# A change to a kernel

A Trainium2 kernel in Tile for eight cores. Each change is traced through the code before it is run; then its result is given, and at the end why.

## The inputs

From the reference program:

~~~python
kernel_name = 'mk_decoder_preln_d1_seqx_r8_758483'
~~~

The reference program's inputs, by name, type and shape, before any split over the cores:

~~~text
x: bfloat16 [16, 56, 128]
ctx_768: bfloat16 [16, 1500, 96]
L0_attn_W_qkv: bfloat16 [128, 384]
L0_attn_b_qkv: bfloat16 [384]
L0_attn_W_out: bfloat16 [128, 128]
L0_attn_b_out: bfloat16 [128]
L0_xattn_Wq: bfloat16 [128, 1024]
L0_xattn_Wkv: bfloat16 [96, 2048]
L0_xattn_Wproj: bfloat16 [1024, 128]
L0_xattn_bproj: bfloat16 [128]
L0_ffn_gate_w: bfloat16 [8, 128]
L0_ffn_ln_gamma: bfloat16 [128]
L0_ffn_ln_beta: bfloat16 [128]
L0_ffn_fc1s: bfloat16 [8, 512, 128]
L0_ffn_b1s: bfloat16 [8, 512]
L0_ffn_fc2s: bfloat16 [8, 128, 512]
L0_ffn_b2s: bfloat16 [8, 128]
~~~

## The kernel

This version passes the check below.

~~~python
import numpy as np
import ml_dtypes
import concourse.bass as bass
from concourse import mybir
F32 = mybir.dt.float32
BF = mybir.dt.bfloat16
FH = mybir.dt.float16
ALU = mybir.AluOpType
ACTF = mybir.ActivationFunctionType
AX = mybir.AxisListType
ENG = mybir.EngineType
EPS = 1e-5
ALL = [list(range(8))]
TIE = 2.0 ** -37
LO, HI = 1e-25, 1e18
def input_shard_spec():
    m = ("core_a", "core_b", "hbm")
    return {
        "x": (m, None, None),
        "ctx_768": (m, None, None),
        "L0_xattn_Wq": (None, m),
        "L0_xattn_Wproj": (m, None),
        "L0_ffn_fc1s": (m, None, None),
        "L0_ffn_fc2s": (m, None, None),
        "L0_ffn_b1s": (m, None),
    }
def _consts():
    p = np.arange(128)
    c = np.zeros((128, 16), np.float32)
    for j in range(4):
        c[:, j] = ((p // 8) % 4 == j)
    c[:, 4] = p < 127
    c[:, 5] = p == 127
    c[:, 6] = p % 64 < 56
    q = p % 64
    for e in range(8):
        c[:, 8 + e] = ((q < 24) & (q % 8 == e)) * 1.0 - ((q >= 32) & (q < 56) & ((q - 32) % 8 == e)) + ((q >= 56) & (q < 60))
    t = np.arange(896)
    idx = np.stack([-(t // 128) * 128 * TIE, -(t % 128) * TIE]).astype(ml_dtypes.bfloat16)
    own = np.zeros((8, 128, 128), np.float32)
    for r in range(8):
        i = 112 * r + np.where(p < 64, np.minimum(p, 55), 56 + np.minimum(p - 64, 55))
        for h in (0, 64):
            own[r, h:h + 24], own[r, h + 56:h + 58] = 1, 1
            own[r, h + 58], own[r, h + 59] = (i // 128) * 128 * TIE, (i % 128) * TIE
    own = own.astype(ml_dtypes.bfloat16)
    eo = np.zeros((128, 2, 56), np.float16)
    for b in range(2):
        for s in range(56):
            eo[64 * b + s, s % 2, 28 * b + s // 2] = 1
    return c, idx, own, eo
def kernel(tc, ins, outs):
    nc = tc.nc
    V, S, G, T, SY = nc.vector, nc.scalar, nc.gpsimd, nc.tensor, nc.sync
    out = outs[0]
    ins = {k: v[tuple(slice(None) for _ in v.shape)] for k, v in ins.items()}
    cnp, inp, onp, enp = _consts()
    ctab = nc.inline_tensor(cnp, name="ctab")
    itab = nc.inline_tensor(inp, name="itab")
    otab = nc.inline_tensor(onp, name="otab")
    etab = nc.inline_tensor(enp.reshape(128, 112), name="etab")
    with tc.sbuf_pool(name="sb", bufs=1) as sb, tc.psum_pool(name="ps", bufs=1) as ps, \
            tc.manual_schedule(engines={ENG.PE, ENG.DVE, ENG.Activation, ENG.SP, ENG.Pool}):
        def t(shape, dt, name, tag=None, bufs=None):
            return sb.tile(shape, dt, name=name, tag=tag or name, bufs=bufs or 1)
        def psS(name, shape=(128, 2, 512), dt=F32):
            return ps.tile(list(shape), dt, name=name, tag="S", bufs=2)
        def psO(i, name, shape=(128, 512), dt=F32):
            return ps.tile(list(shape), dt, name=name, tag=f"O{i}", bufs=1)
        def psM(shape, dt, name):
            return ps.tile(shape, dt, name=name, tag="M", bufs=2)
        def gather(dst, src):
            with tc.collective(replica_groups=ALL, shared_outs=[dst], sems=1) as cc:
                (rv,) = cc.sems
                cc.remote_dma_broadcast_einops(dst, src, remote_sem=rv, repeat="R p f -> S p R f")
                cc.wait_inc(rv, 16, acquire=[dst])
        xs = t([128, 128], BF, "xs")
        xflat = ins["x"].rearrange("b s d -> (b s) d")
        V.memset(xs[96:128, :], 0.0)
        wz = t([128, 512], BF, "wz")
        V.memset(wz[:], 0.0)
        def warm(dst, n, cols=512):
            for _ in range(n):
                T.matmul(dst[:, 0:cols], lhsT=wz[:, 0:128], rhs=wz[:, 0:cols], start=True, stop=True)
        SY.dma_start(xs[0:64, :], xflat[0:64])
        S.dma_start(xs[64:120, :], xflat[56:112])
        cst = t([128, 16], F32, "cst")
        SY.dma_start(cst[:], ctab[:, :])
        wqkv = t([128, 384], BF, "wqkv")
        S.dma_start(wqkv[:], ins["L0_attn_W_qkv"][:, :])
        wq2 = t([128, 128], BF, "wq2")
        SY.dma_start(wq2[:], ins["L0_xattn_Wq"][:, :])
        wp2 = t([128, 128], BF, "wp2")
        SY.dma_start(wp2[:], ins["L0_xattn_Wproj"][:, :])
        S.preload_act_table(ACTF.Exp)
        ident = t([128, 128], BF, "ident")
        V.memset(ident[:], 1.0)
        rows = t([3, 128], BF, "rows")
        rowp = t([1, 256], BF, "rowp")
        G.affine_select(out=ident[:], in_=ident[:], pattern=[[-1, 128]], compare_op=ALU.is_equal, fill=0.0, base=0, channel_multiplier=1)
        G.dma_start(rows[:], ins["L0_attn_b_qkv"].rearrange("(a b) -> a b", a=3))
        y1 = [t([125, 12, 97], BF, f"y{b}") for b in range(2)]
        G.memset(y1[0][:, :, 96:97], 1.0)
        G.memset(y1[1][:, :, 96:97], 1.0)
        P1 = t([128, 904], BF, "P1")
        G.memset(P1[:, 896:904], 1.0)
        pid = G.partition_id()
        identf = t([128, 128], F32, "identf")
        G.tensor_copy(identf[:], ident[:])
        identh = t([128, 128], FH, "identh")
        mhalf = t([128, 1], F32, "mhalf")
        V.memset(mhalf[:], -0.5)
        onesf = t([128, 128], BF, "onesf")
        G.memset(onesf[:], 1.0)
        ones1 = t([1, 128], BF, "ones1")
        V.memset(ones1[:], 1.0)
        v9 = t([128, 16, 9], FH, "v9")
        V.memset(v9[:], 0.0)
        V.memset(v9[0:56, :, 8:9], 1.0)
        V.memset(v9[64:120, :, 8:9], 1.0)
        oT = t([96, 16, 2, 64], FH, "oT")
        V.memset(oT[:, :, :, 56:64], 0.0)
        V.tensor_copy(identh[:], ident[:])
        wout = t([128, 128], BF, "wout")
        ysrc = [ins["ctx_768"][b].rearrange("(p t) c -> p t c", t=12) for b in range(2)]
        SY.dma_start(y1[0][0:112, :, 0:96], ysrc[0][0:112])
        SY.dma_start(y1[0][112:125, :, 0:96], ysrc[0][112:125])
        SY.dma_start(wout[:], ins["L0_attn_W_out"][:, :])
        f1 = t([128, 4, 128], BF, "f1")
        SY.dma_start(f1[:], ins["L0_ffn_fc1s"][0].rearrange("(c p) d -> p c d", p=128))
        f2 = t([128, 512], BF, "f2")
        SY.dma_start(f2[:], ins["L0_ffn_fc2s"][0])
        g8 = t([8, 128], BF, "g8")
        SY.dma_start(g8[:], ins["L0_ffn_gate_w"][:, :])
        rows2 = t([2, 128], BF, "rows2")
        SY.dma_start(rows2[0:1, :], ins["L0_ffn_ln_gamma"].unsqueeze(0))
        SY.dma_start(rows2[1:2, :], ins["L0_ffn_ln_beta"].unsqueeze(0))
        SY.dma_start(y1[1][0:112, :, 0:96], ysrc[1][0:112])
        SY.dma_start(y1[1][112:125, :, 0:96], ysrc[1][112:125])
        b1r = t([128, 512], BF, "b1r")
        SY.dma_start(b1r[:], ins["L0_ffn_b1s"][0].partition_broadcast(128))
        wk2 = t([96, 128], BF, "wk2")
        wv2 = t([96, 128], BF, "wv2")
        G.dma_start(wk2[:], ins["L0_xattn_Wkv"][:, bass.ds(pid * 128, 128)])
        def norm(src, tag, mid=None):
            st = t([128, 6], F32, tag + "st")
            mv = t([128, 2], F32, tag + "mv")
            ve = t([128, 1], F32, tag + "ve")
            rs = t([128, 1], F32, tag + "rs")
            V.bn_stats(st[:], src)
            V.bn_aggr(mv[:], st[:])
            V.tensor_scalar(ve[:], mv[:, 1:2], EPS, None, op0=ALU.add)
            G.tensor_tensor(rs[:], ve[:], mhalf[:], ALU.pow)
            if mid is not None:
                mid()
            xn = t([128, 128], FH, tag + "xn")
            V.tensor_scalar(xn[:], src, mv[:, 0:1], rs[:], op0=ALU.subtract, op1=ALU.mult)
            return xn
        xn = norm(xs[:], "l1")
        G.dma_start(wv2[:], ins["L0_xattn_Wkv"][:, bass.ds(pid * 128 + 1024, 128)])
        G.dma_start(rowp[:, 0:128], ins["L0_attn_b_out"].unsqueeze(0))
        G.dma_start(rowp[:, 128:256], ins["L0_xattn_bproj"].unsqueeze(0))
        w0 = psS("w0")[:, 0, :]
        warm(w0, 8)
        warm(w0, 1, 256)
        pr = psS("pr", (128, 3), BF)
        T.transpose(pr[:], rows[:], ident[0:3, 0:3])
        cols = t([128, 5], F32, "cols")
        S.copy(cols[:, 0:3], pr[:])
        cq = t([128, 1], F32, "cq")
        S.activation(cq[:], cols[:, 0:1], ACTF.Copy, scale=cst[:, 3:4])
        pt = psM([128, 128], FH, "pt1")
        T.transpose(pt[:], xn[:], identh[:])
        xnT = t([128, 128], FH, "xnT")
        V.tensor_copy(xnT[:], pt[:])
        warm(w0, 1, 256)
        pq_ = psM([128, 128], F32, "pq_")
        T.matmul(pq_[:], lhsT=wqkv[:, 0:128], rhs=xnT[:], start=True, stop=True)
        pk_ = psO(0, "pk_", (128, 128))
        T.matmul(pk_[:], lhsT=wqkv[:, 128:256], rhs=xnT[:], start=True, stop=True)
        pq2 = psO(1, "pq2", (128, 128))
        T.matmul(pq2[:], lhsT=wqkv[:, 0:128], rhs=xnT[:], start=True, stop=True)
        pv = psM([128, 128], F32, "pv")
        T.matmul(pv[:], lhsT=xnT[:], rhs=wqkv[:, 256:384], start=True, stop=True)
        qm = t([128, 3, 128], FH, "qm")
        qm3 = t([128, 128], FH, "qm3")
        kT = t([128, 128], FH, "kT")
        V.scalar_tensor_tensor(out=qm[:], in0=pq_[:].unsqueeze(1).to_broadcast([128, 3, 128]), scalar=cols[:, 0:1],
                               in1=cst[:, 0:3].unsqueeze(2).to_broadcast([128, 3, 128]), op0=ALU.add, op1=ALU.mult)
        S.activation(kT[:], pk_[:], ACTF.Identity, bias=cols[:, 1:2])
        S.activation(qm3[:], pq2[:], ACTF.Identity, scale=cst[:, 3:4], bias=cq[:])
        V.tensor_scalar(v9[:, :, 0:8], pv[:].rearrange("p (h d) -> p h d", d=8), cst[:, 6:7], None, op0=ALU.mult)
        warm(w0, 3)
        for half in range(2):
            s1 = psS(f"s1{half}")
            for g2 in range(2):
                g = half * 2 + g2
                gr = slice(32 * g, 32 * g + 32)
                for b in range(2):
                    T.matmul(s1[64 * b:64 * b + 64, g2, 0:168].rearrange("p (j q) -> p j q", j=3),
                             lhsT=kT[gr, 64 * b:64 * b + 64], rhs=qm[gr, :, 64 * b:64 * b + 56], start=True, stop=True)
                    T.matmul(s1[64 * b:64 * b + 64, g2, 168:224],
                             lhsT=kT[gr, 64 * b:64 * b + 64], rhs=qm3[gr, 64 * b:64 * b + 56], start=True, stop=True)
            S.activation(P1[:, half * 448:half * 448 + 448].rearrange("p (g c) -> p g c", g=2), s1[:, :, 0:224], ACTF.Exp)
        w1 = psO(1, "w1")
        warm(w1, 3)
        o1 = psM([128, 16, 9], F32, "o1")
        for h in range(16):
            for b in range(2):
                T.matmul(o1[64 * b:64 * b + 64, h, :], lhsT=P1[64 * b:64 * b + 64, h * 56:h * 56 + 64],
                         rhs=v9[64 * b:64 * b + 64, h, :], start=True, stop=True)
        gm = t([8, 1], F32, "gm")
        gc = t([8, 128], F32, "gc")
        gT = t([128, 8], F32, "gT")
        py0 = psS("py0", (96, 2, 8, 128), BF)
        def y0t(lo, hi):
            for k in range(lo, hi):
                T.transpose(py0[:, k // 6, k % 6, 0:125], y1[0][:, k, 0:96], ident[0:125, 0:125])
        pw = psM([128, 320], BF, "pw")
        T.transpose(pw[:, 0:128], wq2[:], ident[:])
        T.transpose(pw[:, 128:224], wk2[:], ident[0:96, 0:96])
        T.transpose(pw[:, 224:320], wv2[:], ident[0:96, 0:96])
        wT = t([128, 320], BF, "wT")
        S.copy(wT[:], pw[:])
        y0t(0, 4)
        warm(w1, 1)
        rcall = t([128, 30], F32, "rcall")
        rc1 = rcall[:, 0:16]
        V.reciprocal(rc1, o1[:, :, 8])
        on1 = t([128, 16, 8], FH, "on1")
        V.tensor_tensor(on1[:], o1[:, :, 0:8], rc1.unsqueeze(2).to_broadcast([128, 16, 8]), ALU.mult)
        pam = [psO(i, f"pam{i}") for i in range(2)]
        aw = t([128, 2, 96], FH, "aw")
        mw = t([96, 2, 128], FH, "mw")
        for i in range(2):
            r = slice(64 * i, 64 * i + 64)
            T.matmul(pam[i][:, 0:96], lhsT=wT[r, 0:128], rhs=wT[r, 128:224], start=True, stop=True)
            S.copy(aw[:, i, :], pam[i][:, 0:96])
        awa = t([128, 8, 192], FH, "awa")
        mwa = t([96, 8, 256], FH, "mwa")
        gather(awa[:], aw[:].rearrange("p a c -> p (a c)"))
        V.reduce_sum(gm[:], g8[:], axis=AX.X)
        V.tensor_scalar(gc[:], g8[:], 128.0, gm[:], op0=ALU.mult, op1=ALU.subtract)
        pa = psM([128, 128], FH, "pa")
        T.transpose(pa[:], on1[:].rearrange("p h d -> p (h d)"), identh[:])
        aT = t([128, 128], FH, "aT")
        V.tensor_scalar(aT[:], pa[:], cols[:, 2:3], float(1.0 / np.sqrt(128.0)), op0=ALU.add, op1=ALU.mult)
        y0t(4, 8)
        po = psM([128, 128], F32, "po")
        T.matmul(po[:], lhsT=ones1[:], rhs=rowp[:, 0:128], start=True, stop=False)
        T.matmul(po[:], lhsT=aT[:], rhs=wout[:], start=False, stop=True)
        x1 = t([128, 128], F32, "x1")
        V.tensor_tensor(x1[:], po[:], xs[:], ALU.add)
        y0t(8, 12)
        pgx = psM([128, 512], F32, "pgx")
        pgc = pgx[:, 0:8]
        T.transpose(pgc, gc[:], identf[0:8, 0:8])
        S.mul(gT[:], pgc, 1.0 / 128.0)
        for i in range(2):
            r = slice(64 * i, 64 * i + 64)
            T.matmul(pam[i][0:96, 128:256], lhsT=wT[r, 224:320], rhs=wp2[r, :], start=True, stop=True)
        yT = [t([97, 12, 128], BF, f"yT{b}") for b in range(2)]
        for i in range(2):
            S.copy(mw[:, i, :], pam[i][0:96, 128:256])
        S.copy(yT[0][0:96, :, 0:125].rearrange("p (a k) c -> p a k c", a=2), py0[:, :, 0:6, 0:125])
        C1 = t([128, 128], FH, "C1")
        G.affine_select(out=C1[:], in_=ident[:], pattern=[[0, 128]], compare_op=ALU.not_equal, fill=-1.0, base=-127, channel_multiplier=1)
        warm(pgx[:, 128:512], 1, 384)
        def mid():
            py = psO(0, "py10", (96, 6, 128), BF)
            for k in range(6):
                T.transpose(py[:, k, 0:125], y1[1][:, k, 0:96], ident[0:125, 0:125])
            V.tensor_copy(yT[1][0:96, 0:6, 0:125], py[:, :, 0:125])
        xn2 = norm(x1[:], "l2", mid)
        gather(mwa[:], mw[:].rearrange("p a c -> p (a c)"))
        pr2 = psM([128, 2], BF, "pr2")
        T.transpose(pr2[:], rows2[:], ident[0:2, 0:2])
        S.copy(cols[:, 3:5], pr2[:])
        LW = t([128, 128], FH, "LW")
        fT = t([128, 1024], FH, "fT")
        fraw = t([128, 512], BF, "fraw")
        fw = t([128, 8, 1024], FH, "fw")
        pf = psS("pf", (128, 2, 1024), BF)
        for c in range(4):
            T.transpose(pf[:, 0, 128 * c:128 * c + 128], f1[:, c, :], ident[:])
        for c in range(4):
            T.transpose(pf[:, 1, 128 * c:128 * c + 128], f2[:, 128 * c:128 * c + 128], ident[:])
        S.copy(fraw[:], pf[:, 0, 0:512])
        py11 = psO(1, "py11", (96, 6, 128), BF)
        for k in range(6):
            T.transpose(py11[:, k, 0:125], y1[1][:, 6 + k, 0:96], ident[0:125, 0:125])
        S.copy(yT[1][0:96, 6:12, 0:125], py11[:, :, 0:125])
        warm(pgx[:, 128:512], 1, 256)
        pt2 = psM([128, 128], FH, "pt2")
        T.transpose(pt2[:], xn2[:], identh[:])
        xn2T = t([128, 128], FH, "xn2T")
        V.tensor_copy(xn2T[:], pt2[:])
        qT = [[t([96, 448], FH, f"qT{b}{i}") for i in range(2)] for b in range(2)]
        def queries(b, i, eng):
            pq = psM([96, 448], F32, f"pq{b}{i}") if b == 0 else psO(i, f"pq{b}{i}", (96, 448))
            for k in range(8):
                h = 8 * i + k
                T.matmul(pq[:, k * 56:k * 56 + 56], lhsT=awa[:, h // 2, 96 * (h % 2):96 * (h % 2) + 96],
                         rhs=xn2T[:, 64 * b:64 * b + 56], start=True, stop=True)
            (eng.copy if eng is S else eng.tensor_copy)(qT[b][i][:], pq[:])
        queries(0, 0, V)
        queries(0, 1, S)
        V.tensor_copy(fT[:, 512:1024], pf[:, 1, 0:512])
        b2r = t([128, 1024], BF, "b2r")
        G.memset(b2r[:], 0.0)
        SY.dma_start(b2r[0:1, :], ins["L0_ffn_b2s"].rearrange("e d -> (e d)").unsqueeze(0))
        EO = t([128, 112], FH, "EO")
        SY.dma_start(EO[:], etab[:, :])
        spa = t([128, 8, 112], BF, "spa")
        G.memset(spa[:], 1.0)
        for h in (0, 64):
            SY.dma_start(spa[h + 56:h + 58].rearrange("p r f -> p (r f)"), itab[:, :])
        own = t([128, 128], BF, "own")
        G.dma_start(own[:], otab[bass.ds(pid, 1)].rearrange("r p f -> (r p) f"))
        sel = [t([128, 128], BF, f"sel{e}") for e in range(8)]
        EF = t([128, 112], F32, "EF")
        G.tensor_copy(EF[:], EO[:])
        hs = [t([128, 4, 2, 64], FH, f"hs{i}") for i in range(4)]
        for i in range(4):
            G.memset(hs[i][:, :, :, 56:64], 0.0)
        def side(i):
            if i in (0, 1):
                queries(1, i, V)
            if i == 2:
                V.tensor_scalar(LW[:], C1[:], cols[:, 3:4], None, op0=ALU.mult)
                V.tensor_copy(LW[:, 127:128], cols[:, 4:5])
            if i == 5:
                pf3 = psM([128, 512], F32, "pf3")
                T.matmul(pf3[:], lhsT=LW[:], rhs=fraw[:], start=True, stop=True)
                V.scalar_tensor_tensor(out=fT[:, 0:512], in0=b1r[:], scalar=cst[:, 5:6], in1=pf3[:], op0=ALU.mult, op1=ALU.add)
                gather(fw[:], fT[:])
        on1b = t([128, 3, 96], FH, "on1b")
        on = [t([128, 7, 96], FH, f"on{b}") for b in range(2)]
        rc = [[rcall[:, 16 + 7 * b + 4 * i:20 + 7 * b + 3 * i] for i in range(2)] for b in range(2)]
        oo = {}
        Ps = {}
        def smm(b, k):
            s2 = psS(f"s2{b}_{k}")
            for i in range(2):
                T.matmul(s2[0:125, i, 0:448], lhsT=yT[b][0:96, k, 0:125], rhs=qT[b][i][:], start=True, stop=True)
            P = t([125, 896], BF, f"P{b}_{k}", tag="P", bufs=5)
            S.activation(P[:].rearrange("p (a c) -> p a c", a=2), s2[0:125, :, 0:448], ACTF.Exp, scale=0.125)
            Ps[b, k] = P
        def pvmm(b, k):
            if k == 0:
                oo[b] = [psO(i, f"oo{b}{i}") if b == 0 else psM([128, 512], F32, f"oo{b}{i}") for i in range(2)]
            P = Ps.pop((b, k))
            for j in range(7):
                bank, col = (0, j) if j < 4 else (1, j - 4)
                T.matmul(oo[b][bank][:, col * 97:col * 97 + 97], lhsT=P[:, 128 * j:128 * j + 128], rhs=y1[b][:, k, :],
                         start=(k == 0 and j in (0, 4)), stop=(k == 11), skip_group_check=True)
        def normalize(b):
            for i, lo, n in ((0, 0, 4), (1, 4, 3)):
                o3 = oo[b][i][:, 0:97 * n].rearrange("p (j c) -> p j c", c=97)
                V.reciprocal(rc[b][i], o3[:, :, 96])
                V.tensor_tensor(on[b][:, lo:lo + n, :], o3[:, :, 0:96], rc[b][i].unsqueeze(2).to_broadcast([128, n, 96]), ALU.mult)
        pend = []
        for i in range(24):
            b, k = divmod(i, 12)
            smm(b, k)
            pend.append((b, k))
            lag = 2
            while len(pend) > lag:
                pvmm(*pend.pop(0))
                if pend[0] == (1, 0):
                    normalize(0)
            side(i)
            if i == 16:
                tc.mark_branch_hint_location("guard", hint=0, engines=[ENG.PE])
        pot0 = psO(0, "pot0", (96, 896), FH)
        for j in range(7):
            T.transpose(pot0[:, 128 * j:128 * j + 128], on[0][:, j, :], identh[:])
        V.tensor_copy(oT[:, :, 0, 0:56], pot0[:].rearrange("p (h s) -> p h s", s=56))
        for bk in pend:
            pvmm(*bk)
        w2 = psS("w2")[:, 0, :]
        warm(w2, 1)
        o3 = [oo[1][i][:, 0:97 * n].rearrange("p (j c) -> p j c", c=97) for i, n in ((0, 4), (1, 3))]
        for i in range(2):
            V.reciprocal(rc[1][i], o3[i][:, :, 96])
        for j in range(3):
            S.activation(on1b[:, j, :], o3[1][:, j, 0:96], ACTF.Copy, scale=rc[1][1][:, j:j + 1])
        V.tensor_tensor(on[1][:, 0:4, :], o3[0][:, :, 0:96], rc[1][0].unsqueeze(2).to_broadcast([128, 4, 96]), ALU.mult)
        ck = t([128, 30], F32, "ck")
        cnt = t([128, 1], F32, "cnt")
        flag = t([1, 1], mybir.dt.int32, "flag")
        V.tensor_scalar(ck[:], rcall[:], LO, HI, op0=ALU.max, op1=ALU.min)
        V.scalar_tensor_tensor(out=ck[:], in0=ck[:], scalar=1.0, in1=rcall[:], op0=ALU.mult, op1=ALU.is_equal, accum_out=cnt[:])
        pota = psO(1, "pota", (96, 512), FH)
        for j in range(4):
            T.transpose(pota[:, 128 * j:128 * j + 128], on[1][:, j, :], identh[:])
        V.tensor_copy(oT[:, 0:9, 1, 0:56], pota[:, 0:504].rearrange("p (h s) -> p h s", s=56))
        potb = psS("potb", (96, 512), FH)
        for j in range(3, 7):
            T.transpose(potb[:, 128 * j - 384:128 * j - 256], on[1][:, 3, :] if j == 3 else on1b[:, j - 4, :], identh[:])
        S.copy(oT[:, 9:16, 1, 0:56], potb[:, 120:512].rearrange("p (h s) -> p h s", s=56))
        S.preload_act_table(ACTF.Gelu_apprx_tanh)
        pfl = psM([1, 1], F32, "pfl")
        T.matmul(pfl[:], lhsT=cnt[:], rhs=mhalf[:], start=True, stop=True)
        V.tensor_scalar(flag[:], pfl[:], 1920.0, 2.0, op0=ALU.add, op1=ALU.mult)
        px = psM([128, 128], F32, "px")
        x2 = t([128, 128], F32, "x2")
        T.matmul(px[:], lhsT=ones1[:], rhs=rowp[:, 128:256], start=True, stop=False)
        for h in range(16):
            T.matmul(px[:], lhsT=oT[:, h].rearrange("p b s -> p (b s)"), rhs=mwa[:, h // 2, 128 * (h % 2):128 * (h % 2) + 128], start=False, stop=(h == 15))
        bad = nc.values_load(flag[0:1, 0:1], min_val=0, max_val=7680)
        def stable():
            for b in range(2):
                G.memset(yT[b][96:97], 1.0)
            sc = t([128, 16, 56], F32, "sc")
            mx = t([128, 16], F32, "mx")
            Pq = t([128, 16, 64], BF, "Pq")
            V.memset(Pq[:, :, 56:64], 0.0)
            for half in range(2):
                ss = psS(f"ss{half}")
                for g2 in range(2):
                    g = half * 2 + g2
                    gr = slice(32 * g, 32 * g + 32)
                    for j in range(4):
                        for b in range(2):
                            q = qm[gr, j, 64 * b:64 * b + 64] if j < 3 else qm3[gr, 64 * b:64 * b + 64]
                            T.matmul(ss[64 * b:64 * b + 64, g2, 56 * j:56 * j + 56], lhsT=q, rhs=kT[gr, 64 * b:64 * b + 56], start=True, stop=True)
                h8 = slice(8 * half, 8 * half + 8)
                for g2 in range(2):
                    h4 = slice(8 * half + 4 * g2, 8 * half + 4 * g2 + 4)
                    sv = ss[:, g2, 0:224].rearrange("p (j k) -> p j k", j=4)
                    V.tensor_reduce(mx[:, h4], sv, axis=AX.X, op=ALU.max)
                    V.tensor_tensor(sc[:, h4], sv, mx[:, h4].unsqueeze(2).to_broadcast([128, 4, 56]), ALU.subtract)
                S.activation(Pq[:, h8, 0:56], sc[:, h8], ACTF.Exp)
            vb = []
            for b in range(2):
                pvb = psO(b, f"pvb{b}")
                v_ = t([128, 16, 9], FH, f"vb{b}")
                for h2 in range(2):
                    T.matmul(pvb[64 * h2:64 * h2 + 64, 0:128], lhsT=xnT[:, 64 * b:64 * b + 64], rhs=wqkv[:, 256:384], start=True, stop=True)
                V.tensor_scalar(v_[:, :, 0:8], pvb[:, 0:128].rearrange("p (h d) -> p h d", d=8), cst[:, 6:7], None, op0=ALU.mult)
                V.tensor_copy(v_[:, :, 8:9], cst[:, 6:7].unsqueeze(1).to_broadcast([128, 16, 1]))
                vb.append(v_)
            os_ = [psO(h2, f"os{h2}") for h2 in range(2)]
            rs_ = t([128, 8, 2], F32, "rs_")
            ons = t([128, 8, 2, 8], FH, "ons")
            Pt = t([128, 128], BF, "Pt")
            Pqv = Pq[:].rearrange("p h k -> p (h k)")
            vf = t([128, 2, 18], FH, "vf")
            onr = t([128, 8, 18], F32, "onr")
            with tc.For_i(0, 8) as hp:
                pp = psS("pp", (128, 2, 1024), BF)
                T.transpose(pp[:, 0, 0:128], Pqv[:, bass.ds(hp * 128, 128)], ident[:])
                V.tensor_copy(Pt[:], pp[:, 0, 0:128])
                for b in range(2):
                    V.tensor_copy(vf[:, b, :], vb[b][:].rearrange("p h d -> p (h d)")[:, bass.ds(hp * 18, 18)])
                for h2 in range(2):
                    hr = slice(64 * h2, 64 * h2 + 64)
                    for b in range(2):
                        T.matmul(os_[h2][64 * b:64 * b + 64, 0:9], lhsT=Pt[hr, 64 * b:64 * b + 64], rhs=vf[hr, b, 9 * h2:9 * h2 + 9], start=True, stop=True)
                    V.tensor_copy(onr[:, bass.ds(hp, 1), 9 * h2:9 * h2 + 9], os_[h2][:, 0:9].unsqueeze(1))
            for h2 in range(2):
                ov_ = onr[:, :, 9 * h2:9 * h2 + 9]
                V.reciprocal(rs_[:, :, h2], ov_[:, :, 8])
                V.tensor_tensor(ons[:, :, h2, :], ov_[:, :, 0:8], rs_[:, :, h2].unsqueeze(2).to_broadcast([128, 8, 8]), ALU.mult)
            pas = psM([128, 128], FH, "pas")
            T.transpose(pas[:], ons[:].rearrange("p a h d -> p (a h d)"), identh[:])
            aTs = t([128, 128], FH, "aTs")
            V.tensor_scalar(aTs[:], pas[:], cols[:, 2:3], float(1.0 / np.sqrt(128.0)), op0=ALU.add, op1=ALU.mult)
            pos = psM([128, 128], F32, "pos")
            T.matmul(pos[:], lhsT=ones1[:], rhs=rowp[:, 0:128], start=True, stop=False)
            T.matmul(pos[:], lhsT=aTs[:], rhs=wout[:], start=False, stop=True)
            V.tensor_tensor(x1[:], pos[:], xs[:], ALU.add)
            xns = norm(x1[:], "l2s")
            pts = psM([128, 128], FH, "pts")
            T.transpose(pts[:], xns[:], identh[:])
            V.tensor_copy(xn2T[:], pts[:])
            qF = [t([97, 896], FH, f"qF{b}") for b in range(2)]
            onS = t([128, 7, 96], FH, "onS")
            rcs = t([128, 7], F32, "rcs")
            mm = t([128, 2], F32, "mm")
            nm = t([128, 1], FH, "nm")
            Pf = t([125, 896], BF, "Pf")
            with tc.For_i(0, 8) as c:
                pqs = psO(0, "pqs", (96, 2, 128))
                for i in range(2):
                    T.matmul(pqs[:, i, :], lhsT=awa[:, bass.ds(c, 1), 96 * i:96 * i + 96].rearrange("p a c -> p (a c)"), rhs=xn2T[:], start=True, stop=True)
                for b in range(2):
                    V.tensor_copy(qF[b][0:96, bass.ds(c * 112, 112)].rearrange("p (a s) -> p a s", a=2), pqs[:, :, 64 * b:64 * b + 56])
            for b in range(2):
                pm = psM([1, 896], FH, f"pm{b}")
                with tc.For_i(0, 7) as j:
                    sa = psS(f"sa{b}")
                    sb_ = psS(f"sb{b}")
                    for k3 in range(3):
                        dst = sa[:, k3, 0:500] if k3 < 2 else sb_[:, 0, 0:500]
                        T.matmul(dst.rearrange("p (a c) -> p a c", a=4), lhsT=qF[b][0:96, bass.ds(j * 128, 128)],
                                 rhs=yT[b][0:96, 4 * k3:4 * k3 + 4, 0:125], start=True, stop=True)
                    V.tensor_reduce(mm[:, 0:1], sa[:, :, 0:500], axis=AX.XY, op=ALU.max)
                    V.tensor_reduce(mm[:, 1:2], sb_[:, 0, 0:500], axis=AX.X, op=ALU.max)
                    V.tensor_scalar(nm[:], mm[:, 0:1], mm[:, 1:2], -1.0, op0=ALU.max, op1=ALU.mult)
                    T.transpose(pm[0:1, bass.ds(j * 128, 128)], nm[:], identh[:])
                V.tensor_copy(qF[b][96:97, :], pm[:])
                of = [psO(i, f"of{b}{i}") for i in range(2)]
                for i in range(2):
                    T.matmul(of[i][:, 0:388], lhsT=wz[:, 0:128], rhs=wz[:, 0:388], start=True, stop=False, skip_group_check=True)
                with tc.For_i(0, 12) as k:
                    sx = psS(f"sx{b}")
                    for i in range(2):
                        T.matmul(sx[0:125, i, 0:448], lhsT=yT[b][:, bass.ds(k, 1), 0:125].rearrange("p a c -> p (a c)"), rhs=qF[b][:, 448 * i:448 * i + 448], start=True, stop=True)
                    S.activation(Pf[:].rearrange("p (a c) -> p a c", a=2), sx[0:125, :, 0:448], ACTF.Exp, scale=0.125)
                    for j in range(7):
                        bank, col = (0, j) if j < 4 else (1, j - 4)
                        T.matmul(of[bank][:, col * 97:col * 97 + 97], lhsT=Pf[:, 128 * j:128 * j + 128], rhs=y1[b][:, bass.ds(k, 1), :].rearrange("p a c -> p (a c)"),
                                 start=False, stop=False, skip_group_check=True)
                for i, lo, n in ((0, 0, 4), (1, 4, 3)):
                    o4 = of[i][:, 0:97 * n].rearrange("p (j c) -> p j c", c=97)
                    V.reciprocal(rcs[:, lo:lo + n], o4[:, :, 96])
                    V.tensor_tensor(onS[:, lo:lo + n, :], o4[:, :, 0:96], rcs[:, lo:lo + n].unsqueeze(2).to_broadcast([128, n, 96]), ALU.mult)
                pot = psM([96, 896], FH, f"pots{b}")
                with tc.For_i(0, 7) as j:
                    T.transpose(pot[:, bass.ds(j * 128, 128)], onS[:, bass.ds(j, 1), :].rearrange("p a c -> p (a c)"), identh[:])
                V.tensor_copy(oT[:, :, b, 0:56], pot[:].rearrange("p (h s) -> p h s", s=56))
            T.matmul(px[:], lhsT=ones1[:], rhs=rowp[:, 128:256], start=True, stop=False, skip_group_check=True)
            oTv = oT[:].rearrange("p h b s -> p (h b s)")
            with tc.For_i(0, 8) as c:
                for i in range(2):
                    T.matmul(px[:], lhsT=oTv[:, bass.ds(c * 256 + 128 * i, 128)], rhs=mwa[:, bass.ds(c, 1), 128 * i:128 * i + 128].rearrange("p a c -> p (a c)"),
                             start=False, stop=False, skip_group_check=True)
            S.preload_act_table(ACTF.Gelu_apprx_tanh)
        with tc.If(bad != 0, preferred_fallthrough_block=True, label="guard"):
            stable()
        V.tensor_tensor(x2[:], px[:], x1[:], ALU.add)
        pxt = psM([128, 128], F32, "pxt")
        T.transpose(pxt[:], x2[:], identf[:])
        w4 = psS("w4")[:, 0, :]
        warm(w4, 2)
        x2T = t([128, 128], F32, "x2T")
        S.copy(x2T[:], pxt[:])
        st3 = t([128, 6], F32, "st3")
        mv3 = t([128, 2], F32, "mv3")
        V.bn_stats(st3[:], x2[:])
        V.bn_aggr(mv3[:], st3[:])
        ve3 = t([128, 2], F32, "ve3")
        V.tensor_scalar(ve3[:, 0:1], mv3[:, 1:2], EPS, None, op0=ALU.add)
        V.tensor_scalar(ve3[:, 1:2], mv3[:, 1:2], 1.0 + EPS, EPS * EPS, op0=ALU.mult, op1=ALU.add)
        rs3 = t([128, 2], F32, "rs3")
        G.tensor_tensor(rs3[:], ve3[:], mhalf[:].to_broadcast([128, 2]), ALU.pow)
        pg = psS("pg", (128, 8))
        T.matmul(pg[:], lhsT=x2T[:], rhs=gT[:], start=True, stop=True)
        oe = [psO(i, f"oe{i}") for i in range(2)]
        for i in range(2):
            T.matmul(oe[i][:], lhsT=onesf[:], rhs=b2r[:, 512 * i:512 * i + 512], start=True, stop=False, skip_group_check=True)
        v3 = t([128, 3, 8], F32, "v3")
        th = t([128, 8], F32, "th")
        S.activation(th[:], pg[:], ACTF.Tanh, scale=rs3[:, 0:1])
        z = t([128, 128], FH, "z")
        V.tensor_scalar(z[:], x2[:], mv3[:, 0:1], rs3[:, 1:2], op0=ALU.subtract, op1=ALU.mult)
        u = t([128, 128], F32, "u")
        xu = t([128, 128], F32, "xu")
        pz = psM([128, 128], FH, "pz")
        T.transpose(pz[:], z[:], identh[:])
        zT = t([128, 128], FH, "zT")
        S.activation(zT[:], pz[:], ACTF.Identity, scale=cst[:, 4:5], bias=cst[:, 5:6])
        V.tensor_scalar(v3[:, 0, :], th[:], 1.0, 0.5, op0=ALU.add, op1=ALU.mult)
        vb = v3[:].rearrange("p a e -> p (a e)").bitcast(BF).rearrange("p (n two) -> p n two", two=2)[:, :, 1]
        V.tensor_tensor(v3[:, 1, :], v3[:, 0, :], vb[:, 0:8], ALU.subtract)
        V.tensor_tensor(v3[:, 2, :], v3[:, 1, :], vb[:, 8:16], ALU.subtract)
        warm(w4, 1)
        V.tensor_scalar(u[:], x2[:], mv3[:, 0:1], rs3[:, 0:1], op0=ALU.subtract, op1=ALU.mult)
        psp = psM([128, 128], BF, "psp")
        for h in (0, 32, 96):
            T.transpose(psp[h:h + 24, :], vb, ident[:])
        warm(w4, 1)
        spT = t([24, 112], BF, "spT")
        V.tensor_copy(spT[:].rearrange("p (b s) -> p b s", b=2), psp[0:24, :].rearrange("p (b s) -> p b s", b=2)[:, :, 0:56])
        gather(spa[0:24], spT[:])
        for h in (32, 96):
            V.tensor_copy(own[h:h + 24, :], psp[h:h + 24, :])
        for e in range(4):
            V.tensor_scalar(sel[e][:], own[:], cst[:, 8 + e:9 + e], None, op0=ALU.mult)
        V.tensor_copy(spa[64:88], spa[0:24])
        V.tensor_tensor(xu[:], x2[:], u[:], ALU.add)
        Ev = t([128, 4, 112], FH, "Ev")
        for e in range(4, 8):
            G.tensor_scalar(sel[e][:], own[:], cst[:, 8 + e:9 + e], None, op0=ALU.mult)
        for e in range(4):
            G.tensor_scalar(Ev[:, e, :], EO[:], v3[:, 0, 4 + e:5 + e], None, op0=ALU.mult)
        oes = [t([128, 4, 128], FH, f"oes{i}") for i in range(2)]
        zv = zT[:].rearrange("p (b s) -> p b s", b=2)[:, :, 0:56]
        def fc1(e):
            ph = psS(f"ph{e}")[:, 0, 0:448] if e < 2 else psM([128, 448], F32, f"ph{e}")[:]
            for c in range(4):
                T.matmul(ph[:, 112 * c:112 * c + 112].rearrange("p (b s) -> p b s", b=2),
                         lhsT=fw[:, e, 128 * c:128 * c + 128], rhs=zv, start=True, stop=True)
            S.activation(hs[e % 4][:, :, :, 0:56], ph.rearrange("p (c b s) -> p c b s", b=2, s=56), ACTF.Gelu_apprx_tanh)
        def fc2(e):
            for c in range(4):
                T.matmul(oe[e // 4][:, (e % 4) * 128:(e % 4) * 128 + 128], lhsT=hs[e % 4][:, c].rearrange("p b s -> p (b s)"),
                         rhs=fw[:, e, 512 + 128 * c:640 + 128 * c], start=False, stop=(c == 3), skip_group_check=True)
        dw = [t([128, 112], FH, f"dw{e}") for e in range(8)]
        acts = (5, 7)
        rank = [t([128, 2], F32, f"rank{e}") for e in range(8)]
        dds = {}
        def dmm(e):
            if e in acts:
                dds[e] = [psM([128, 448], F32, f"dd{e}{i}") for i in range(2)]
                ap = [d[:] for d in dds[e]]
            else:
                dds[e] = psS(f"dd{e}")
                ap = [dds[e][:, i, 0:448] for i in range(2)]
            for i in range(2):
                r = slice(64 * i, 64 * i + 64)
                T.matmul(ap[i], lhsT=sel[e][r], rhs=spa[r, 4 * i:4 * i + 4, :], start=True, stop=True)
        def rk(e):
            dd = dds.pop(e)
            if e in acts:
                for i in range(2):
                    jk = t([128, 448], BF, f"jk{e}{i}", tag="jka", bufs=1)
                    S.activation(jk[:], dd[i][:], ACTF.Sign, accum_out=rank[e][:, i:i + 1])
            else:
                jk = t([128, 2, 448], BF, f"jk{e}", tag="jkv", bufs=2)
                V.tensor_scalar(jk[:], dd[:, :, 0:448], 0.0, None, op0=ALU.is_gt, op1=ALU.add, accum_out=rank[e][:, 0:1])
        def weigh(e):
            thr = 111.5
            if e in acts:
                th_ = t([128, 1], F32, f"thr{e}")
                V.tensor_scalar(th_[:], rank[e][:, 1:2], -1.0, -672.0, op0=ALU.mult, op1=ALU.add)
                thr = th_[:]
            if e < 4:
                w = t([128, 1], F32, f"w{e}")
                V.scalar_tensor_tensor(out=w[:], in0=rank[e][:, 0:1], scalar=thr, in1=v3[:, 0, e:e + 1], op0=ALU.is_lt, op1=ALU.mult)
                G.tensor_scalar(dw[e][:], EO[:], w[:], None, op0=ALU.mult)
            else:
                V.scalar_tensor_tensor(out=dw[e][:], in0=rank[e][:, 0:1].to_broadcast([128, 112]), scalar=thr,
                                       in1=Ev[:, e - 4, :], op0=ALU.is_lt, op1=ALU.mult)
        def comb(e, stop=False):
            for i in range(2):
                T.matmul(res[i][:], lhsT=dw[e][:, 56 * i:56 * i + 56], rhs=oes[e // 4][:, e % 4, :], start=False, stop=stop, skip_group_check=True)
        for e in range(4):
            fc1(e)
        fc2(0)
        dmm(0)
        rk(0)
        fc2(1)
        dmm(1)
        rk(1)
        fc1(4)
        fc2(2)
        fc1(5)
        fc2(3)
        weigh(0)
        dmm(2)
        rk(2)
        S.copy(oes[0][:], oe[0][:].rearrange("p (e d) -> p e d", e=4))
        fc1(6)
        fc2(4)
        weigh(1)
        dmm(3)
        rk(3)
        fc1(7)
        fc2(5)
        weigh(2)
        dmm(4)
        rk(4)
        fc2(6)
        dmm(5)
        rk(5)
        fc2(7)
        weigh(3)
        dmm(6)
        rk(6)
        S.copy(oes[1][:], oe[1][:].rearrange("p (e d) -> p e d", e=4))
        dmm(7)
        rk(7)
        weigh(4)
        res = [psO(i, f"res{i}", (56, 128)) for i in range(2)]
        for i in range(2):
            T.matmul(res[i][:], lhsT=EF[:, 56 * i:56 * i + 56], rhs=xu[:], start=True, stop=False, skip_group_check=True)
        for e in range(5):
            comb(e)
        weigh(5)
        comb(5)
        weigh(6)
        comb(6)
        weigh(7)
        comb(7, True)
        ro = t([56, 256], BF, "ro")
        V.tensor_copy(ro[:, 0:128], res[0][:])
        S.copy(ro[:, 128:256], res[1][:])
        every = t([56, 8, 256], BF, "every")
        gather(every[:], ro[:])
        ov = out.rearrange("(r b) s e -> r (b s e)", r=8).rearrange("r (p f) -> p r f", f=256)
        SY.dma_start(ov, every[:])
~~~

## The check

Each version is built for the chip and then run in the instruction-level simulator with its race detector on. The run must end, and the outputs must be finite and agree with the reference within bounds. A version can fail by a data race, a semaphore race, a deadlock, NaN or inf, wrong values, a read of memory that it has not written, or a refusal by the build. The simulator fills memory that was never written with NaN and refuses most reads of bytes that still belong to an earlier tile. Tile gives a tile its slot at its first write; tiles of one tag take their slots in the order in which the code first writes them, while other ready work may be reordered; a deadlock over slots is found when the kernel is built. The race detector takes semaphore waits and drains, with what follows from them, as order. Queue order serves between TensorE's matmuls and transposes, except in the row-tile case below; on another engine it does not order a compute instruction's write after an earlier compute instruction's read, whatever the distance. It also counts as data races, when nothing orders them, two engines on one PSUM bank and 32-partition quadrant, reads included; two matmuls from different row tiles of one tiling mode into one bank and quadrant; and two Pool instructions in which different Q7 cores both read or both write the same 16 partitions, the cores being counted from each operand's start partition. A wait on an engine's compute instruction covers its earlier compute instructions. Most reads of SBUF or PSUM bytes last written under another tensor's name are refused, padding included.

## Change 1, to the kernel above

~~~diff
--- before.py
+++ after.py
@@ -422,15 +422,13 @@
                     g = half * 2 + g2
                     gr = slice(32 * g, 32 * g + 32)
                     for j in range(4):
-                        for b in range(2):
-                            q = qm[gr, j, 64 * b:64 * b + 64] if j < 3 else qm3[gr, 64 * b:64 * b + 64]
-                            T.matmul(ss[64 * b:64 * b + 64, g2, 56 * j:56 * j + 56], lhsT=q, rhs=kT[gr, 64 * b:64 * b + 56], start=True, stop=True)
+                        T.matmul(ss[:, g2, 128 * j:128 * j + 128], lhsT=qm[gr, j, :] if j < 3 else qm3[gr, :], rhs=kT[gr, :], start=True, stop=True)
                 h8 = slice(8 * half, 8 * half + 8)
-                for g2 in range(2):
-                    h4 = slice(8 * half + 4 * g2, 8 * half + 4 * g2 + 4)
-                    sv = ss[:, g2, 0:224].rearrange("p (j k) -> p j k", j=4)
-                    V.tensor_reduce(mx[:, h4], sv, axis=AX.X, op=ALU.max)
-                    V.tensor_tensor(sc[:, h4], sv, mx[:, h4].unsqueeze(2).to_broadcast([128, 4, 56]), ALU.subtract)
+                for b in range(2):
+                    tr = slice(64 * b, 64 * b + 64)
+                    sv = ss[tr].rearrange("p g (j k) -> p (g j) k", j=4)[:, :, 64 * b:64 * b + 56]
+                    V.tensor_reduce(mx[tr, h8], sv, axis=AX.X, op=ALU.max)
+                    V.tensor_tensor(sc[tr, h8], sv, mx[tr, h8].unsqueeze(2).to_broadcast([64, 8, 56]), ALU.subtract)
                 S.activation(Pq[:, h8, 0:56], sc[:, h8], ACTF.Exp)
             vb = []
             for b in range(2):
@@ -480,16 +478,16 @@
             rcs = t([128, 7], F32, "rcs")
             mm = t([128, 2], F32, "mm")
             nm = t([128, 1], FH, "nm")
-            Pf = t([125, 896], BF, "Pf")
+            Pf = [t([125, 896], BF, f"Pf{b}") for b in range(2)]
             with tc.For_i(0, 8) as c:
                 pqs = psO(0, "pqs", (96, 2, 128))
                 for i in range(2):
                     T.matmul(pqs[:, i, :], lhsT=awa[:, bass.ds(c, 1), 96 * i:96 * i + 96].rearrange("p a c -> p (a c)"), rhs=xn2T[:], start=True, stop=True)
                 for b in range(2):
                     V.tensor_copy(qF[b][0:96, bass.ds(c * 112, 112)].rearrange("p (a s) -> p a s", a=2), pqs[:, :, 64 * b:64 * b + 56])
-            for b in range(2):
-                pm = psM([1, 896], FH, f"pm{b}")
-                with tc.For_i(0, 7) as j:
+            pm = [psO(b, f"pm{b}", (1, 896), FH) for b in range(2)]
+            with tc.For_i(0, 7) as j:
+                for b in range(2):
                     sa = psS(f"sa{b}")
                     sb_ = psS(f"sb{b}")
                     for k3 in range(3):
@@ -499,28 +497,32 @@
                     V.tensor_reduce(mm[:, 0:1], sa[:, :, 0:500], axis=AX.XY, op=ALU.max)
                     V.tensor_reduce(mm[:, 1:2], sb_[:, 0, 0:500], axis=AX.X, op=ALU.max)
                     V.tensor_scalar(nm[:], mm[:, 0:1], mm[:, 1:2], -1.0, op0=ALU.max, op1=ALU.mult)
-                    T.transpose(pm[0:1, bass.ds(j * 128, 128)], nm[:], identh[:])
-                V.tensor_copy(qF[b][96:97, :], pm[:])
-                of = [psO(i, f"of{b}{i}") for i in range(2)]
+                    T.transpose(pm[b][0:1, bass.ds(j * 128, 128)], nm[:], identh[:])
+            for b in range(2):
+                V.tensor_copy(qF[b][96:97, :], pm[b][:])
+            of = [[psO(i, f"of0{i}") for i in range(2)], [psM([128, 512], F32, "of10"), psS("of11", (128, 512))]]
+            for b in range(2):
                 for i in range(2):
-                    T.matmul(of[i][:, 0:388], lhsT=wz[:, 0:128], rhs=wz[:, 0:388], start=True, stop=False, skip_group_check=True)
-                with tc.For_i(0, 12) as k:
+                    T.matmul(of[b][i][:, 0:388], lhsT=wz[:, 0:128], rhs=wz[:, 0:388], start=True, stop=False, skip_group_check=True)
+            with tc.For_i(0, 12) as k:
+                for b in range(2):
                     sx = psS(f"sx{b}")
                     for i in range(2):
                         T.matmul(sx[0:125, i, 0:448], lhsT=yT[b][:, bass.ds(k, 1), 0:125].rearrange("p a c -> p (a c)"), rhs=qF[b][:, 448 * i:448 * i + 448], start=True, stop=True)
-                    S.activation(Pf[:].rearrange("p (a c) -> p a c", a=2), sx[0:125, :, 0:448], ACTF.Exp, scale=0.125)
+                    S.activation(Pf[b][:].rearrange("p (a c) -> p a c", a=2), sx[0:125, :, 0:448], ACTF.Exp, scale=0.125)
                     for j in range(7):
                         bank, col = (0, j) if j < 4 else (1, j - 4)
-                        T.matmul(of[bank][:, col * 97:col * 97 + 97], lhsT=Pf[:, 128 * j:128 * j + 128], rhs=y1[b][:, bass.ds(k, 1), :].rearrange("p a c -> p (a c)"),
+                        T.matmul(of[b][bank][:, col * 97:col * 97 + 97], lhsT=Pf[b][:, 128 * j:128 * j + 128], rhs=y1[b][:, bass.ds(k, 1), :].rearrange("p a c -> p (a c)"),
                                  start=False, stop=False, skip_group_check=True)
+            for b in range(2):
                 for i, lo, n in ((0, 0, 4), (1, 4, 3)):
-                    o4 = of[i][:, 0:97 * n].rearrange("p (j c) -> p j c", c=97)
+                    o4 = of[b][i][:, 0:97 * n].rearrange("p (j c) -> p j c", c=97)
                     V.reciprocal(rcs[:, lo:lo + n], o4[:, :, 96])
                     V.tensor_tensor(onS[:, lo:lo + n, :], o4[:, :, 0:96], rcs[:, lo:lo + n].unsqueeze(2).to_broadcast([128, n, 96]), ALU.mult)
-                pot = psM([96, 896], FH, f"pots{b}")
-                with tc.For_i(0, 7) as j:
-                    T.transpose(pot[:, bass.ds(j * 128, 128)], onS[:, bass.ds(j, 1), :].rearrange("p a c -> p (a c)"), identh[:])
-                V.tensor_copy(oT[:, :, b, 0:56], pot[:].rearrange("p (h s) -> p h s", s=56))
+                pot = psS(f"pots{b}", (96, 2048), FH)
+                for j in range(7):
+                    T.transpose(pot[:, j * 128:j * 128 + 128], onS[:, j, :], identh[:])
+                V.tensor_copy(oT[:, :, b, 0:56], pot[:, 0:896].rearrange("p (h s) -> p h s", s=56))
             T.matmul(px[:], lhsT=ones1[:], rhs=rowp[:, 128:256], start=True, stop=False, skip_group_check=True)
             oTv = oT[:].rearrange("p h b s -> p (h b s)")
             with tc.For_i(0, 8) as c:
~~~

### Trace

1. Hunks in order.
 - Hunk 1: the fallback's self-attention scores become one 128x128 matmul per (g, j) into `ss[:, g2, 128*j:128*j+128]` (tag S). The reduce and subtract now run per batch half `tr` over 8 heads.
 - Hunk 2: `Pf` becomes two [125, 896] BF tiles. `pm` moves from tag M to O0/O1, shape (1, 896) FH. The `For_i(0, 7)` loop now holds both batches.
 - Hunk 3: `of` becomes four tiles (O0, O1, M, S) and the `For_i(0, 12)` loop covers both batches. `pots{b}` moves from M to S with shape (96, 2048) FH, and its transposes are unrolled statically.
 - All of it is inside `stable()`, under `tc.If(bad != 0 ...)`.

2. Score extents. For j=0 the output is columns 0:128, for j=1 it is 128:256, and for j=3 it is 384:512. A row of `ss[:, g2]` is 512 fp32 = 2 KiB, so each g2 fills exactly one bank and no matmul crosses banks. The operands are `qm[gr, j, :]` and `kT[gr, :]`, 32 partitions by 128 columns. Both were written over all 128 columns by the full-width `scalar_tensor_tensor` and `S.activation(kT[:], ...)`; `qm3` likewise. The source `xs` has rows 0:64 and 64:120 from DMA and 120:128 from the memset, so the padding is finite.

3. Do two row tiles share a bank? g=0 writes bank 0 of `ss0` and g=1 writes bank 1. g=2 and g=3 write the two banks of `ss1`, which is the other S slot. Each bank therefore sees a single row tile while its tile is live, and the row-tile collision on the PSUM page of the Trainium skill does not arise. A 32-row operand starting at 0/32/64/96 with output from partition 0 is a legal tile position.

4. Indices of the reduction. `ss[tr].rearrange("p g (j k) -> p (g j) k", j=4)` has g stride 512 = 4*128, so (g j) merges to 8 steps of 128. The slice `64 * b:64 * b + 56` gives [64, 8, 56]. Head index is 8*half + 4*g2 + j, the order of `h8`. For b=0, queries 0:64 take keys 0:56; for b=1, queries 64:128 take keys 64:120. The old code computed those same pairs. The cross-batch blocks are written and never read. `mx[tr, h8]` is [64, 8] and broadcasts to [64, 8, 56]; `sc[tr, h8]` matches. Only one tensor input is in PSUM. Both halves of `sc` and `mx` are written before `S.activation` reads `sc[:, h8]`.

5. O tags. The order is `pqs` (O0), then `pm0` (O0) and `pm1` (O1), then `of00` and `of01`. `os_` on O0/O1 was last read into `onr`, before `pqs`. `pm` is 896*2 = 1792 bytes, one bank. In the 7-trip loop, j=0 writes columns 0:128, j=3 writes 384:512 and j=6 writes 768:896, so the whole row exists before `V.tensor_copy(qF[b][96:97, :], pm[b][:])`. Those copies release both slots ahead of the `of0*` zeroing matmuls. No cycle is present.

6. M tag, two slots. `px` holds one from before the If until `x2`. `pas`, `pos` and `pts` pass through the other in turn. `of10` then takes it. Does any M tile get requested while `px` and `of10` are both live? `pm` and `pots` were the only candidates and both have left M. The next is `pxt`, after `of10` is read by the b=1 normalisation. That question closes.

7. S tag, two slots of 2 banks. In the max loop, `sa0`, `sb0`, `sa1`, `sb1` rotate through two slots; each is read by a `tensor_reduce` before the tile two places later needs it. After the loop `of11` takes one slot and keeps it. In the 12-trip loop `sx0` and `sx1` share the remaining slot: `sx0` is read by its Exp, then `sx1` is written, read, and freed within the trip. Trip 0, trip 6 and trip 11 behave alike. Afterwards `pots0` takes the slot `sx1` left. `of11` is then read for b=1, and `pots1` finds a slot once `pots0` or `of11` is finished. None of `of11`'s readers needs `pots1`. `pots0` waits only for Exp's read and b=0's `onS`. No circular wait forms.

8. Accumulation bits. The four zeroing matmuls cover columns 0:388 with `start=True`, each in its own bank. In the loop `j=0..3` writes columns up to 388 in bank index 0 and `j=4..6` up to 291 in index 1, all `start=False`. The `sx` matmuls with `start=True` clear bits in their own banks only; `of11` is in the other S slot, so its partial sums survive. As the PSUM page of the Trainium skill states, `first_mm` clears only the bank it writes.

9. Do the unfinished groups upset later users? `of10` and `of11` never get `stop=True`, and their banks later serve `pots1`, `warm(w4)` or `pxt`, which do not skip the group check. The skill gives no effect to `last_mm`. `px` too gets no `stop=True` in the fallback, and its M bank later takes plain transposes such as `pz`. How the group check treats reuse under a new tile is not printed; this is the one residual doubt.

10. Shared SBUF scratch. `mm`, `nm`, `onS` and `rcs` are reused between b=0 and b=1. `nm` is read by the PE transpose before VectorE rewrites it, and Tile's tracked WAR edge generates that wait; `onS` is covered the same way. `Pf` is split, so each batch has its own, and both halves of its columns are written by Exp before the PV matmuls read them. The added 1792 bytes are minor.

11. `pots{b}`: 2048 FH = 4096 bytes is the tag's slot size. The transposes write 0:896, 1792 bytes in the first bank, FH to FH, and the copy reads exactly 0:896 through `rearrange("p (h s) -> p h s", s=56)`, 16 heads of 56. The unwritten remainder is not read. `onS[:, j, :]` is [128, 96], giving [96, 128].

12. Weighing. No certain fault appears on any schedule, and the branch is guarded by `bad != 0`, so its body executes only if a reciprocal leaves the LO..HI range. The riskiest new access is `of11`, pinned in an S slot across the loop; `S.activation(Pf[b]...)`, reading each `sx{b}` before the next is written, frees the other slot and closes it. The forecast is a pass, with some doubt over the groups of step 9.

Verdict before the run: it passes the check (chance of passing: 85 in 100).

### Result

The version passed the check.

## Why change 1 passed

A near version deadlocked:

~~~text
concourse.bass_interp.DeadlockException: Deadlock detected!
Tile pm0_977 (needed by I-979, BassTileLoopBlock from kernel.py::489) is waiting for a slot of tag 'M' of pool 'ps' (bufs=2); only 1 of that tag's slots is held (by px_817), but this control-flow block can't start until as many are free as its body uses.
If the tiles on a line above must be live at the same time, raise bufs= for their tag or give some of them another tag.
Core 0, ins I-1009, InstTensorCopy from kernel.py::502 deadlocked waiting for instruction I-999, InstMatmult from kernel.py::500 to complete in instruction I-1009
[cut]
~~~

From that version to this one:

~~~diff
--- before.py
+++ after.py
@@ -486,5 +486,5 @@
                 for b in range(2):
                     V.tensor_copy(qF[b][0:96, bass.ds(c * 112, 112)].rearrange("p (a s) -> p a s", a=2), pqs[:, :, 64 * b:64 * b + 56])
-            pm = [psM([1, 896], FH, f"pm{b}") for b in range(2)]
+            pm = [psO(b, f"pm{b}", (1, 896), FH) for b in range(2)]
             with tc.For_i(0, 7) as j:
                 for b in range(2):
@@ -501,5 +501,5 @@
             for b in range(2):
                 V.tensor_copy(qF[b][96:97, :], pm[b][:])
-            of = [[psO(i, f"of0{i}") if b == 0 else psM([128, 512], F32, f"of1{i}") for i in range(2)] for b in range(2)]
+            of = [[psO(i, f"of0{i}") for i in range(2)], [psM([128, 512], F32, "of10"), psS("of11", (128, 512))]]
             for b in range(2):
                 for i in range(2):
~~~

The fallback runs while `px` holds one of tag M's two slots: `px` is first written before the `If` and read after it, in `V.tensor_tensor(x2[:], px[:], x1[:], ALU.add)`. Merging the two batches under one loop makes pairs of tiles live together.

The near version took both `pm` tiles from M. They are first written inside `For_i(0, 7)`, so the loop body uses two M slots. The message states the deciding rule: the block "can't start until as many are free as its body uses". Only one was free, and `px_817` held the other for a reader after the `If`. This build-time deadlock gives no program.

Here `pm = [psO(b, f"pm{b}", (1, 896), FH) for b in range(2)]` uses O0 and O1, which `pqs` and `os_` are finished with. The copies into `qF[b][96:97, :]` free them for `of00` and `of01`.

The near version's `of10` and `of11`, both in M beside `px`, would make three live tiles for two slots; that is likely a second deadlock, not run by itself. Now `of10` takes M's free slot and `of11` an S slot. The other S slot serves `sx0` and `sx1` in turn, because each trip's Exp reads `sx{b}` out. `pots0` follows there.

The trace in hindsight. The forecast was right. Steps 5 to 7 decided it: `pm` on O0 and O1, `px` plus `of10` filling M's two slots, and `of11` fixed in S while `sx0` and `sx1` share the remaining slot. The recount agrees: 4 × 97 = 388 and 3 × 97 = 291 columns, 896 × 2 = 1792 bytes, 2048 × 2 = 4096 bytes for `pots{b}`. Step 7 followed slots tile by tile and did not state the block-start rule that the message gives. Step 9's doubt, whether groups left without `stop=True` trouble later tiles in those banks, rested on unprinted behaviour of the group check.

To carry over. When two batches are merged into one hardware loop, count per pool tag the tiles live together, including one held across the enclosing `If` such as `px`, and check that the slots the loop body uses, apart from those its own tiles already hold as `of11` does here, are free before it starts.
